# A change to a kernel

A Trainium2 kernel in Tile. Each change is traced through the code before it is run; then its result is given, and at the end why.

## The inputs

From the reference program:

~~~python
kernel_name = 'mk_perceiver_d1_seqx_r2_5fee95'
~~~

The reference program's inputs, by name, type and shape:

~~~text
x: float32 [32, 64, 512]
ctx_1024: float32 [32, 1601, 512]
mask_BxS2_bk0: bool [32, 1601]
L0_xattn_rms_scale: float32 [512]
L0_xattn_q_w: float32 [4, 512, 128]
L0_xattn_kv_w: float32 [2, 1, 512, 128]
L0_xattn_out_w: float32 [4, 128, 512]
L0_attn_WQ: float32 [512, 512]
L0_attn_WK: float32 [512, 512]
L0_attn_WV: float32 [512, 512]
L0_attn_WO: float32 [512, 512]
L0_ffn_W_fc: float32 [2048, 512]
L0_ffn_ln_w: float32 [2048]
L0_ffn_ln_b: float32 [2048]
L0_ffn_W_proj: float32 [512, 2048]
~~~

## The kernel

This version passes the check below. Parts that the changes do not touch are left out, as marked.

~~~python
from contextlib import ExitStack
import numpy as np
import concourse.bass as bass
import concourse.tile as tile
from concourse import mybir
from concourse._compat import with_exitstack
from concourse.masks import make_identity
F32 = mybir.dt.float32
I32 = mybir.dt.int32
F32R = mybir.dt.float32r
U8 = mybir.dt.uint8
AF = mybir.ActivationFunctionType
ALU = mybir.AluOpType
AX = mybir.AxisListType
PSUM = bass.MemoryType.PSUM
P = 128
B, T, D = 32, 64, 512
S = 1601
NT = B * T // P
DC = D // P
NH, HD = 4, 128
MASK_FILL = -2.3819763e38
HEADS, DK = 16, 32
CAUSAL_FILL = -3.0e38
FF = 2048
GT = 4
GT = 4
FC = FF // P
# ... lines 29 to 38 stand in the diff
def perceiver_kernel(ctx: ExitStack, tc: tile.TileContext, a: dict, out: bass.AP):
    nc = tc.nc
    x_in = a["x"].rearrange("b t d -> (b t) d")
    out2 = out.rearrange("b t d -> (b t) d")
    mem = a["ctx_1024"]
    const = ctx.enter_context(tc.tile_pool(name="const", bufs=1))
    xpool = ctx.enter_context(tc.tile_pool(name="xres", bufs=1))
    small = ctx.enter_context(tc.tile_pool(name="small", bufs=4))
    norm = ctx.enter_context(tc.tile_pool(name="norm", bufs=2))
    ident = const.tile([P, P], F32, name="ident")
    make_identity(nc, ident)
    ones = const.tile([P, P], F32, name="ones")
    nc.vector.memset(ones, 1.0)
    neghalf = const.tile([P, HEADS], F32, name="neghalf")
    nc.vector.memset(neghalf, -0.5)
    xs = [xpool.tile([P, D], F32, tag=f"x{t}", name=f"x{t}") for t in range(NT)]
    bank = const.tile([P, 4, FF], F32, name="bank")
    attention_weights = {
        k: bank[:, i].rearrange("p (c d) -> p c d", d=D) for i, k in enumerate(("WQ", "WK", "WV", "WO"))
    }
    qT_all = bank.rearrange("p c (s h t) -> p (c s) h t", h=NH, t=T)
    def centred(src, gain, eps, name):
        stats = small.tile([P, 6], F32, tag="stats", name=f"stats_{name}")
        nc.vector.bn_stats(stats, src)
        mv = small.tile([P, 2], F32, tag="mv", name=f"mv_{name}")
        nc.vector.bn_aggr(mv, stats)
        rs = small.tile([P, 1], F32, tag="rs", name=f"rs_{name}")
        nc.vector.tensor_scalar(rs, mv[:, 1:2], gain, eps, ALU.mult, ALU.add)
        nc.gpsimd.tensor_tensor(rs, rs, neghalf[:, 0:1], ALU.pow)
        xn = norm.tile([P, D], F32, tag="xn", name=f"xn_{name}")
        nc.vector.tensor_scalar(xn, src, mv[:, 0:1], rs, ALU.subtract, ALU.mult)
        return xn
    H = HD // 2
    wkv = const.tile([P, DC, 2, HD], F32, name="wkv")
    wo = const.tile([P, NH, D], F32, name="wo")
    turned_probs = wo.rearrange("p h (k q) -> p (h k) q", q=P)
    ints = const.tile([1, B + 1], I32, name="ints")
    with ExitStack() as st:
        q1 = st.enter_context(tc.tile_pool(name="q1", bufs=1))
        q2 = st.enter_context(tc.tile_pool(name="q2", bufs=2))
        q4 = st.enter_context(tc.tile_pool(name="q4", bufs=4))
        qs_t = st.enter_context(tc.tile_pool(name="qs_t", bufs=2, space=PSUM))
        qs_q = st.enter_context(tc.tile_pool(name="qs_q", bufs=4, space=PSUM))
        qs_r = st.enter_context(tc.tile_pool(name="qs_r", bufs=1, space=PSUM))
        wq = q1.tile([P, DC, NH, HD], F32, name="wq")
        scale1 = q1.tile([P, DC], F32, name="scale1")
        qcos = q1.tile([P, T], F32, name="qcos")
# ... lines 86 to 92 stand in the diff
            nc.sync.dma_start(raws[t], x_in[t * P : (t + 1) * P, :])
        nc.scalar.dma_start(scale1, a["rms"])
        fetch(0)
        for h in range(NH):
            (nc.sync if h % 2 else nc.scalar).dma_start(
                wq[:, :, h, :], a["L0_xattn_q_w"][h].rearrange("(c p) h -> p c h", p=P)
            )
        fetch(1)
        nc.scalar.dma_start(m8, a["maskE"])
        nc.sync.dma_start(qcos, a["qcos"])
        nc.sync.dma_start(qsin, a["qsin"])
        nc.scalar.dma_start(table, a["rank"])
        nc.scalar.dma_start(steps, a["steps"])
        fetch(2)
        fetch(3)
# ... lines 108 to 111 left out
        nc.scalar.dma_start(wo, a["L0_xattn_out_w"].rearrange("n h d -> h n d"))
        nc.vector.tensor_scalar(scale1, scale1, 1.0, None, ALU.add)
        def query_input(g):
            xT = q2.tile([P, DC, 2 * P], F32, tag="xT", name=f"xT_{g}")
            for i in range(2):
                t = 2 * g + i
                xn = centred(raws.pop(t), 1.0 + 1e-6, 1e-11, f"q{t}")
                tp = qs_t.tile([P, DC, P], F32, tag="tp", name=f"tpq_{t}")
                for c in range(DC):
                    nc.tensor.transpose(tp[:, c, :], xn[:, c * P : (c + 1) * P], ident)
                nc.scalar.copy(xT[:, :, i * P : (i + 1) * P], tp)
                if t + 4 < NT:
                    fetch(t + 4)
            return xT
        def queries(g, xT):
            for h in range(NH):
                ps = qs_q.tile([P, 4, T], F32, tag="q", name=f"q_{g}_{h}")
                for c in range(DC):
                    nc.tensor.matmul(
                        ps.rearrange("p b t -> p (b t)"),
                        wq[:, c, h, :],
                        xT[:, c, :],
                        start=(c == 0),
                        stop=(c == DC - 1),
                    )
                t = q2.tile([P, 4, T], F32, tag="rt", name=f"rtq_{g}_{h}")
                u = q2.tile([P, 4, T], F32, tag="ru", name=f"ruq_{g}_{h}")
                wide = lambda v: v.unsqueeze(1).to_broadcast([v.shape[0], 4, T])
                nc.vector.tensor_tensor(t[:H], ps[H:], wide(qsin[H:]), ALU.mult)
                nc.vector.tensor_tensor(t[H:], ps[:H], wide(qsin[:H]), ALU.mult)
                nc.vector.tensor_tensor(u, ps, wide(qcos), ALU.mult)
                nc.gpsimd.tensor_tensor(qT_all[:, 4 * g : 4 * g + 4, h, :], u, t, ALU.add)
# ... lines 144 to 158 stand in the diff
            nc.vector.tensor_tensor(own, key, table[:, 1], ALU.mult)
            mine = q1.tile([B, 1], F32, name="mine")
            nc.vector.tensor_reduce(mine, own, AX.X, ALU.add)
            above = q1.tile([B, B], F32, name="above")
            nc.vector.tensor_scalar(above, key, mine, None, ALU.is_gt)
            rank = q1.tile([B, 1], F32, name="rank")
            nc.vector.tensor_reduce(rank, above, AX.X, ALU.add)
            here = q1.tile([B, B], F32, name="here")
            nc.vector.tensor_scalar(here, table[:, 2], rank, None, ALU.is_equal)
            placed = qs_r.tile([P, 2, B], F32, tag="r", name="placed")
            nc.tensor.matmul(placed[:1, 0], mine, here, start=True, stop=True)
            nc.tensor.matmul(placed[:1, 1], table[:, 3, 0:1], here, start=True, stop=True)
            fits = q1.tile([1, 2, B], F32, name="fits")
            nc.vector.tensor_tensor(fits[:, 0], placed[:1, 0], table[:1, 4], ALU.is_lt)
            nc.vector.tensor_scalar(fits[:, 1], placed[:1, 0], float(B), None, ALU.is_ge)
            fit = q1.tile([1, 1], F32, name="fit")
            nc.vector.tensor_reduce(fit, fits.rearrange("p k b -> p (k b)"), AX.X, ALU.min)
# ... lines 176 to 178 left out
        for c in range(DC):
            (nc.gpsimd if c % 2 else nc.vector).tensor_scalar(
                wq[:, c], wq[:, c], scale1[:, c : c + 1], None, ALU.mult
            )
        for g in range(B // 4):
            after = query_input(g + 1) if g + 1 < B // 4 else None
            queries(g, xT)
            if g == 0:
                ranks()
                for c in range(DC):
                    nc.gpsimd.tensor_scalar(
                        wkv[:, c], wkv[:, c], scale1[:, c : c + 1], None, ALU.mult
                    )
            xT = after
    def load_attention_weights():
        for k, w in attention_weights.items():
            nc.sync.dma_start(w, a[f"L0_attn_{k}"].rearrange("(c p) d -> p c d", p=P))
    def sequence(i, engine=mybir.EngineType.SP):
        return nc.values_load(
            ints[:, i : i + 1],
            engines=[engine],
            min_val=0,
            max_val=B - 1,
            skip_runtime_bounds_check_because="a permutation of the sequences, made by ranking them",
        )
    def cross_last():
# ... lines 205 to 398 stand in the diff
        cw = st.enter_context(tc.tile_pool(name="cw", bufs=1))
        ctp = st.enter_context(tc.tile_pool(name="ctp", bufs=3))
        natp = st.enter_context(tc.tile_pool(name="natp", bufs=3))
        lgp = st.enter_context(tc.tile_pool(name="lgp", bufs=10))
        p3 = st.enter_context(tc.tile_pool(name="p3", bufs=3))
        p2 = st.enter_context(tc.tile_pool(name="p2", bufs=2))
        p1 = st.enter_context(tc.tile_pool(name="p1", bufs=1))
        ps_kv = st.enter_context(tc.tile_pool(name="ps_kv", bufs=3, space=PSUM))
        ps_lg = st.enter_context(tc.tile_pool(name="ps_lg", bufs=2, space=PSUM))
        ps_m = st.enter_context(tc.tile_pool(name="ps_m", bufs=2, space=PSUM))
        ps_e = st.enter_context(tc.tile_pool(name="ps_e", bufs=1, space=PSUM))
        H = HD // 2
        cts, nats, msqs, rstds = {}, {}, {}, {}
        kTs, vTs, vs, lgs, mxs, encTs = {}, {}, {}, {}, {}, {}
        def load_wide(b, k):
            s0, w = SPANS[k]
            ct = ctp.tile([P, DC, SPANS[-1][1]], F32, tag="ct", name=f"ct_{b}_{k}")
            src = a["ctxT"][b].rearrange("(c p) s -> p c s", p=P)
            nc.sync.dma_start(ct[:, :, :w], src[:, :, s0 : s0 + w])
            cts[b, k] = ct
        def load_long(b, c0):
            ids = range(c0, min(NC, c0 + 2))
            nat = natp.tile([P, 2, D], F32, tag="nat", name=f"nat_{b}_{c0}")
            if rows(ids[-1]) == P:
                src = mem[b, c0 * P : (ids[-1] + 1) * P, :]
                nc.sync.dma_start(nat, src.rearrange("(c p) d -> p c d", p=P))
            else:
                nc.sync.dma_start(nat[: rows(c0), 0, :], mem[b, c0 * P : S, :])
            nats[b, c0] = nat
        def squares(b, c0):
            if c0 == 0:
                msqs[b] = small.tile([P, NC], F32, tag="msq", name=f"msq_{b}")
                rstds[b] = small.tile([P, NC], F32, tag="rstd", name=f"rstd_{b}")
            nat = nats.pop((b, c0))
            for j, c in enumerate(range(c0, min(NC, c0 + 2))):
                n = rows(c)
                sq = p1.tile([P, D], F32, tag="sq", name=f"sq_{b}_{c}")
                nc.scalar.activation(
                    sq[:n], nat[:n, j, :], AF.Square, accum_out=msqs[b][:n, c : c + 1]
                )
        def inverse_rms(b, c0, c1):
            n = rows(c1 - 1) if c1 - c0 == 1 else P
            m, r = msqs[b][:n, c0:c1], rstds[b][:n, c0:c1]
            nc.vector.tensor_scalar(r, m, 1.0 / D, 1e-6, ALU.mult, ALU.add)
            nc.gpsimd.tensor_tensor(r, r, neghalf[:n, : c1 - c0], ALU.pow)
        load_wide(0, 0)
        kcos = cw.tile([P, S], F32, name="kcos")
        ksin = cw.tile([P, S], F32, name="ksin")
        nc.scalar.dma_start(kcos, a["kcos"])
        nc.scalar.dma_start(ksin, a["ksin"])
# ... lines 449 to 451 left out
        for t in range(NT):
            nc.scalar.dma_start(xs[t], x_in[t * P : (t + 1) * P, :])
        m8 = cw.tile([P, B, NC], U8, name="m8")
        nc.scalar.dma_start(m8, a["maskT"])
        bias = cw.tile([P, B, NC], F32, name="bias")
        nc.gpsimd.tensor_scalar(bias, m8, -1.0, -MASK_FILL, ALU.add, ALU.mult)
        def keys(b, k):
            s0, w = SPANS[k]
            if k == 0:
                kTs[b] = p2.tile([P, S], F32, tag="kT", name=f"kT_{b}")
            ps = ps_kv.tile([P, 512], F32, tag="kv", name=f"pk_{b}_{k}")
            for c in range(DC):
                nc.tensor.matmul(
                    ps[:, :w], wkv[:, c, 0], cts[b, k][:, c, :w], start=(c == 0), stop=(c == DC - 1)
                )
            t = p2.tile([P, SPANS[-1][1]], F32, tag="rt", name=f"rt_{b}_{k}")
            u = p2.tile([P, SPANS[-1][1]], F32, tag="ru", name=f"ru_{b}_{k}")
            at = slice(s0, s0 + w)
# ... lines 470 to 473 left out
        def values(b, k):
            w = SPANS[k][1]
            if k == 0:
                vs[b] = p2.tile([P, NC, HD], F32, tag="v", name=f"v_{b}")
            ct = cts.pop((b, k))
            ps = ps_kv.tile([P, 512], F32, tag="kv", name=f"pv_{b}_{k}")
# ... lines 480 to 486 left out
        def values_turned(b, k):
            vT, v, r = vTs.pop((b, k)), vs[b], rstds[b]
            tp = ps_m.tile([P, 4, HD], F32, tag="mm", name=f"vt_{b}_{k}")
# ... lines 490 to 505 left out
        def logits(b):
            qT = qT_all[:, b].rearrange("p h t -> p (h t)")
            kT, r = kTs.pop(b), rstds.pop(b)
            mx = p2.tile([P, 2, NQ], F32, tag="mx", name=f"mx_{b}")
            lgs[b] = []
            for c0 in range(0, NC, 2):
                ps = ps_lg.tile([P, 2, NQ], F32, tag="lg", name=f"ps_{b}_{c0}")
                lg = lgp.tile([P, 2, NQ], F32, tag="lg", name=f"lg_{b}_{c0}")
                ids = range(c0, min(NC, c0 + 2))
                for j, c in enumerate(ids):
                    n = rows(c)
                    nc.tensor.matmul(
                        ps[:n, j, :], kT[:, c * P : c * P + n], qT, start=True, stop=True
                    )
                for j, c in enumerate(ids):
                    n = rows(c)
                    nc.vector.tensor_scalar(
                        lg[:n, j, :],
                        ps[:n, j, :],
                        r[:n, c : c + 1],
                        bias[:n, b, c : c + 1],
                        ALU.mult,
                        ALU.add,
                    )
                n, m = rows(ids[-1]), len(ids)
                if c0 == 2:
                    nc.vector.tensor_tensor(mx, lgs[b][0], lg, ALU.max)
                elif c0 > 2:
                    nc.vector.tensor_tensor(mx[:n, :m], mx[:n, :m], lg[:n, :m], ALU.max)
                lgs[b].append(lg)
            nc.vector.tensor_tensor(mx[:, 0], mx[:, 0], mx[:, 1], ALU.max)
            mxs[b] = mx
        def exponentials(b):
            mx = mxs.pop(b)
            tp = ps_m.tile([P, 2, P], F32, tag="mm", name=f"mt_{b}")
            for j in range(2):
                nc.tensor.transpose(tp[:, j, :], mx[:, 0, j * P : (j + 1) * P], ident)
            top = small.tile([P, 2], F32, tag="top", name=f"top_{b}")
            nc.vector.tensor_reduce(top, tp, AX.X, ALU.max)
            diag = p1.tile([P, 2, P], F32, tag="diag", name=f"diag_{b}")
            for j in range(2):
                nc.vector.tensor_scalar(diag[:, j, :], ident, top[:, j : j + 1], None, ALU.mult)
            mb = ps_m.tile([P, NQ], F32, tag="mm", name=f"mb_{b}")
            nc.tensor.matmul(mb, ones, diag.rearrange("p j q -> p (j q)"), start=True, stop=True)
            for i, lg in enumerate(lgs[b]):
                m = min(2, NC - 2 * i)
                n = rows(2 * i + m - 1)
                part = lg[:n, :m]
                nc.vector.tensor_tensor(
                    part, part, mb[:n].unsqueeze(1).to_broadcast([n, m, NQ]), ALU.subtract
                )
                nc.scalar.activation(part, part, AF.Exp)
        def attend(b):
            lg, v = lgs.pop(b), vs.pop(b)
            enc = ps_e.tile([P, NQ], F32, tag="enc", name=f"enc_{b}")
            for c in range(NC):
                n = rows(c)
                nc.tensor.matmul(
                    enc, v[:n, c, :], lg[c // 2][:n, c % 2, :], start=(c == 0), stop=(c == NC - 1)
                )
            tot = p2.tile([P, 2, NQ], F32, tag="tot", name=f"tot_{b}")
            nc.gpsimd.tensor_tensor(tot, lg[0], lg[1], ALU.add)
            for i in range(2, len(lg)):
                m = min(2, NC - 2 * i)
                n = rows(2 * i + m - 1)
                nc.gpsimd.tensor_tensor(tot[:n, :m], tot[:n, :m], lg[i][:n, :m], ALU.add)
            nc.gpsimd.tensor_tensor(tot[:, 0], tot[:, 0], tot[:, 1], ALU.add)
            sums = ps_m.tile([P, NQ], F32, tag="mm", name=f"sums_{b}")
            nc.tensor.matmul(sums, ones, tot[:, 0], start=True, stop=True)
            inv = p2.tile([P, NQ], F32, tag="inv", name=f"inv_{b}")
            nc.vector.reciprocal(inv, sums)
            t, s = b // 2, b % 2
            if s == 0:
                encTs[t] = p2.tile([P, NH, P], F32, tag="encT", name=f"encT_{t}")
            nc.vector.tensor_tensor(
                encTs[t][:, :, s * T : (s + 1) * T],
                enc.rearrange("p (h t) -> p h t", h=NH),
                inv.rearrange("p (h t) -> p h t", h=NH),
                ALU.mult,
            )
        def cross_out(t):
            encT = encTs.pop(t)
            o = ps_m.tile([P, D], F32, tag="mm", name=f"xo_{t}")
            for h in range(NH):
                nc.tensor.matmul(
                    o, encT[:, h, :], wo[:, h, :], start=(h == 0), stop=(h == NH - 1)
                )
            nc.vector.tensor_tensor(xs[t], o, xs[t], ALU.add)
# ... lines 594 to 649 left out
            tot = psum.tile([P, D], F32, tag="mm", name=f"abstot_{name}")
# ... lines 651 to 667 left out
    def self_attention(wf, raw):
        st = ExitStack()
        aw = st.enter_context(tc.tile_pool(name="aw", bufs=1))
        p2 = st.enter_context(tc.tile_pool(name="a2", bufs=2))
        ps_m = st.enter_context(tc.tile_pool(name="as_m", bufs=3, space=PSUM))
# ... lines 673 to 693 left out
                tp = ps_m.tile([P, DC, P], F32, tag="mm", name=f"atp_{g}_{t}")
# ... lines 695 to 705 left out
                ps = ps_m.tile([P, GT * P], F32, tag="mm", name=f"a{w}_{g}_{m}")
# ... lines 707 to 718 left out
                ps = ps_m.tile([P, D], F32, tag="mm", name=f"aV_{g}_{i}")
# ... lines 720 to 762 left out
        def mix(g, t, s, V):
            pT = turned_probs
            for m in range(DC):
                tp = ps_m.tile([P, 4, P], F32, tag="mm", name=f"aptp_{g}_{t}_{m}")
                for r in range(4):
                    nc.tensor.transpose(tp[:, r, :], s[:, r, m, :], ident)
                eng = nc.vector.tensor_copy if m % 2 else nc.scalar.copy
# ... lines 770 to 784 left out
        def self_out(g, t, oT):
            ps = ps_m.tile([P, D], F32, tag="mm", name=f"aout_{g}_{t}")
# ... lines 787 to 793 left out
        for _ in heads(0, xT):
# ... lines 795 to 799 left out
        for i in range(NT):
            g, t = i // GT, i % GT
            if t == 0 and g + 1 < NT // GT:
                steps = heads(g + 1, xT)
# ... lines 804 to 821 left out
    def feed_forward(wf, p_ready, p_quarter, store):
        st = ExitStack()
# ... lines 824 to 827 left out
        ps_m = st.enter_context(tc.tile_pool(name="fs_m", bufs=2, space=PSUM))
        ps_t = st.enter_context(tc.tile_pool(name="fs_t", bufs=2, space=PSUM))
# ... lines 830 to 836 left out
        def hidden(t):
            xn = centred(xs[t], 1.0, 1e-5, f"f{t}")
            tp = ps_t.tile([P, DC, P], F32, tag="tp", name=f"ftp_{t}")
# ... lines 840 to 846 left out
            for k in range(4):
                cols = slice(k * D, (k + 1) * D)
                ps = ps_m.tile([P, D], F32, tag="mm", name=f"fh_{t}_{k}")
# ... lines 850 to 867 left out
        def turned(g, c, hs):
            tp = ps_t.tile([P, GT, P], F32, tag="tp", name=f"htp_{g}_{c}")
            for t in range(GT):
                nc.tensor.transpose(tp[:, t, :], hs[t][:, c * P : (c + 1) * P], ident)
            hT = wo[:, c % 4].rearrange("p (t q) -> p t q", q=P)
            nc.scalar.activation(
                hT, tp, AF.Identity, scale=lnw[:, c : c + 1], bias=lnb[:, c : c + 1]
            )
            hi = ft.tile([P, GT, P], F32R, tag="hTh", name=f"hTh_{g}_{c}")
            lo = ft.tile([P, GT, P], F32R, tag="hTl", name=f"hTl_{g}_{c}")
            halves(hi, lo, hT)
# ... lines 879 to 883 left out
        for g in range(NT // GT):
            after = []
            ys = [ps_y.tile([P, D], F32, tag="y", name=f"y_{g}_{t}") for t in range(GT)]
            ahead = [turned(g, 0, hs), turned(g, 1, hs)]
            for c in range(FC):
                if c + 2 < FC:
                    ahead.append(turned(g, c + 2, hs))
                parts = ahead.pop(0)
                for t in range(GT):
                    for i, part in enumerate(parts):
                        nc.tensor.matmul(
                            ys[t],
                            part[:, t, :],
# ... lines 897 to 900 left out
                if c in (0, 4, 8, 11) and g + 1 < NT // GT:
                    after.append(hidden((g + 1) * GT + len(after)))
            for t in range(GT):
                i = g * GT + t
                nc.vector.tensor_tensor(xs[i], ys[t], xs[i], ALU.add)
# ... lines 906 to 908 left out
    fits = nc.values_load(
# ... lines 910 to 912 left out
        skip_runtime_bounds_check_because="the result of a comparison",
# ... lines 914 to 919 left out
    def store_ranked(t):
        for i in (2 * t, 2 * t + 1):
            half = slice(i % 2 * T, i % 2 * T + T)
            put = nc.sync.dma_start(
                out[bass.ds(sequence(i), 1)].rearrange("b t d -> (b t) d"), xs[t][half, :]
            ).ins
            tc.declare_no_dep(put, group="stores", reason="each sequence is stored once, by its rank")
            tc.add_to_no_dep_group("stores", put)
    def store_plain(t):
        nc.sync.dma_start(out2[t * P : (t + 1) * P, :], xs[t])
    with tc.If(fits > 0) as ways:
        cross_last()
        rest(store_ranked)
    with ways.Else():
        cross_all()
        rest(store_plain)
def rotary(positions):
    half = HD // 2
    freq = np.float32(2.0 / HD) * np.arange(half, dtype=np.float32)
    timescale = np.float32(10000.0) ** freq
# ... lines 940 to 947 stand in the diff
    t[:, 1] = np.eye(B)
    t[:, 2] = ORDER
    t[:, 3] = np.arange(B)[:, None]
    t[:, 4] = B * (np.array(CAP) + 1)
    return t
def constants():
    kc, ks = rotary(np.arange(S))
    qc, qs = rotary(S + np.arange(T))
    q, k = np.arange(P)[:, None], np.arange(P)[None, :]
    seen = (q // T == k // T) & (k <= q)
    made = {
        "kcos": kc.T,
        "ksin": ks.T,
# ... lines 961 to 970 stand in the diff
    import concourse.bacc as bacc
    from concourse.bass_utils import run_bass_kernel_spmd
    given = {n: np.asarray(v) for n, v in inputs.items()}
    arrays = {n: given[n] for n in (
        "x", "ctx_1024", "L0_xattn_q_w", "L0_xattn_kv_w", "L0_xattn_out_w",
        "L0_attn_WQ", "L0_attn_WK", "L0_attn_WV", "L0_attn_WO",
    )}
    arrays["ctxT"] = given["ctx_1024"].transpose(0, 2, 1)
    padded = np.pad(given["mask_BxS2_bk0"], ((0, 0), (0, NC * P - S)))
    arrays["maskT"] = padded.reshape(B, NC, P).transpose(2, 0, 1)
    ends = np.pad(given["mask_BxS2_bk0"], ((0, 0), (NC * P - S, 0)))
    arrays["maskE"] = ends.reshape(B, NC, P)[:, ::-1].transpose(2, 0, 1)
    arrays["mask"] = given["mask_BxS2_bk0"]
    arrays["rms"] = given["L0_xattn_rms_scale"].reshape(DC, P).T
    arrays["W_fcT"] = given["L0_ffn_W_fc"].T
    arrays["W_projT"] = given["L0_ffn_W_proj"].T
    arrays["ln_w"] = given["L0_ffn_ln_w"].reshape(FC, P).T
    arrays["ln_b"] = given["L0_ffn_ln_b"].reshape(FC, P).T
    arrays.update(constants())
    arrays = {n: np.ascontiguousarray(v) for n, v in arrays.items()}
    nc = bacc.Bacc("TRN2", target_bir_lowering=False, num_devices=1)
    aps = {
        n: nc.dram_tensor(f"in_{n}_dram", v.shape, mybir.dt.from_np(v.dtype), kind="ExternalInput").ap()
        for n, v in arrays.items()
    }
    out = nc.dram_tensor("out_0_dram", (B, T, D), F32, kind="ExternalOutput").ap()
# ... lines 997 to 1000 left out
~~~

## The check

Each version is built for the chip and then run in the instruction-level simulator with its race detector on. The run must end, and the outputs must be finite and agree with the reference within bounds. A version can fail by a data race, a semaphore race, a deadlock, NaN or inf, wrong values, a read of memory that it has not written, or a refusal by the build. The simulator fills memory that was never written with NaN and refuses most reads of bytes that still belong to an earlier tile. Tile gives a tile its slot at its first write; tiles of one tag take their slots in the order in which the code first writes them, while other ready work may be reordered; a deadlock over slots is found when the kernel is built. The race detector takes semaphore waits and drains, with what follows from them, as order. Queue order serves between TensorE's matmuls and transposes, except in the row-tile case below; on another engine it does not order a compute instruction's write after an earlier compute instruction's read, whatever the distance. It also counts as data races, when nothing orders them, two engines on one PSUM bank and 32-partition quadrant, reads included; two matmuls from different row tiles of one tiling mode into one bank and quadrant; and two Pool instructions in which different Q7 cores both read or both write the same 16 partitions, the cores being counted from each operand's start partition. A wait on an engine's compute instruction covers its earlier compute instructions. Most reads of SBUF or PSUM bytes last written under another tensor's name are refused, padding included.

## Change 1, to the kernel above

~~~diff
--- before.py
+++ after.py
@@ -29,10 +29,24 @@
 NC = -(-S // P)
 NQ = NH * T
 SPANS = [(0, 3 * P), (3 * P, 3 * P), (6 * P, 3 * P), (9 * P, S - 9 * P)]
-CAPS = [4] * 5 + [3] * 14 + [2] * 9 + [1] * 4
-ORDER = [r for pair in zip(range(B // 2), range(B - 1, 0, -1)) for r in pair]
-CAP = [CAPS[r] for r in ORDER]
-WIN = max(CAPS)
+HALVES = [7] * 4 + [6] * 7 + [5] * 6 + [4] * 5 + [3] * 5 + [2] * 4 + [1]
+def paired():
+    order = []
+    for odd in (1, 0):
+        of = [r for r in range(B) if HALVES[r] % 2 == odd]
+        half = len(of) // 2
+        order += [(of[k], of[-1 - k]) for k in range(half)]
+    kinds = [(HALVES[r], HALVES[q]) for r, q in order]
+    turn = [(7, 1), (7, 3), (5, 3), (5, 5), (6, 4), (4, 4), (6, 2)]
+    return [r for kind in turn for pair, k in zip(order, kinds) if k == kind for r in pair]
+ORDER = paired()
+CAP = [HALVES[r] for r in ORDER]
+PAIRS = list(zip(CAP[::2], CAP[1::2]))
+WIN = max(map(sum, PAIRS)) // 2
+WHOLE = [(7, 1), (7, 3), (5, 5), (6, 4), (6, 2)]
+PART = {(5, 3): (7, 3), (4, 4): (6, 4)}
+TABLE = [WHOLE.index(PART.get(k, k)) for k in PAIRS]
+SKIP = [(sum(PART.get(k, k)) - sum(k)) // 2 for k in PAIRS]
 def rows(c):
     return min(P, S - c * P)
 @with_exitstack
@@ -86,7 +100,7 @@
         qsin = q1.tile([P, T], F32, name="qsin")
         m8 = q1.tile([P, B, NC], U8, name="m8")
         table = q1.tile([B, 5, B], F32, name="table")
-        steps = q1.tile([B, NC], F32, name="steps")
+        steps = q1.tile([B, 2, NC], F32, name="steps")
         raws = {}
         def fetch(t):
             raws[t] = q4.tile([P, D], F32, tag="xraw", name=f"xraw_{t}")
@@ -144,15 +158,27 @@
         def ranks():
             mf = q1.tile([P, B, NC], F32, name="mf")
             nc.vector.tensor_copy(mf, m8)
-            count = qs_r.tile([P, B, NC], F32, tag="r", name="count")
-            flat = lambda v: v.rearrange("p b c -> p (b c)")
-            nc.tensor.matmul(flat(count[:B]), ones[:, :B], flat(mf), start=True, stop=True)
-            tiles = q1.tile([B, B, NC], F32, name="tiles")
-            nc.vector.scalar_tensor_tensor(
-                tiles, count[:B], 0.0, steps.unsqueeze(1).to_broadcast([B, B, NC]), ALU.is_gt, ALU.mult
-            )
+            halves = q1.tile([B, B, 2, NC], F32, name="halves")
+            for k in range(2):
+                part = slice(k * T, (k + 1) * T)
+                count = qs_r.tile([P, B, NC], F32, tag="r", name=f"count_{k}")
+                nc.tensor.matmul(
+                    count[:B].rearrange("p b c -> p (b c)"),
+                    ones[part, :B],
+                    mf[part].rearrange("p b c -> p (b c)"),
+                    start=True,
+                    stop=True,
+                )
+                nc.vector.scalar_tensor_tensor(
+                    halves[:, :, k],
+                    count[:B],
+                    0.0,
+                    steps[:, k].unsqueeze(1).to_broadcast([B, B, NC]),
+                    ALU.is_gt,
+                    ALU.mult,
+                )
             need = q1.tile([B, B], F32, name="need")
-            nc.vector.tensor_reduce(need, tiles, AX.X, ALU.max)
+            nc.vector.tensor_reduce(need, halves.rearrange("p b k c -> p b (k c)"), AX.X, ALU.max)
             key = q1.tile([B, B], F32, name="key")
             nc.vector.scalar_tensor_tensor(key, need, float(B), table[:, 0], ALU.mult, ALU.add)
             own = q1.tile([B, B], F32, name="own")
@@ -205,194 +231,255 @@
         st = ExitStack()
         late2 = st.enter_context(tc.tile_pool(name="late2", bufs=2))
         late3 = st.enter_context(tc.tile_pool(name="late3", bufs=3))
-        ctp = st.enter_context(tc.tile_pool(name="ctp", bufs=3))
-        natp = st.enter_context(tc.tile_pool(name="natp", bufs=3))
         p1 = st.enter_context(tc.tile_pool(name="p1", bufs=1))
         p2 = st.enter_context(tc.tile_pool(name="p2", bufs=2))
         p3 = st.enter_context(tc.tile_pool(name="p3", bufs=3))
-        ps_lg = st.enter_context(tc.tile_pool(name="ps_lg", bufs=1, space=PSUM))
+        natp = st.enter_context(tc.tile_pool(name="natp", bufs=6))
+        ps_lg = st.enter_context(tc.tile_pool(name="ps_lg", bufs=2, space=PSUM))
         ps_pt = st.enter_context(tc.tile_pool(name="ps_pt", bufs=2, space=PSUM))
-        ps_e = st.enter_context(tc.tile_pool(name="ps_e", bufs=1, space=PSUM))
-        ps_m = st.enter_context(tc.tile_pool(name="ps_m", bufs=1, space=PSUM))
+        ps_m = st.enter_context(tc.tile_pool(name="ps_m", bufs=2, space=PSUM))
         ps_kv = st.enter_context(tc.tile_pool(name="ps_kv", bufs=2, space=PSUM))
-        kcos = p1.tile([P, WIN, HD], F32, name="kcos4")
-        ksin = p1.tile([P, WIN, HD], F32, name="ksin4")
-        cts, nats, m8s, biases, rstds, kns, vs, krs, kTs = {}, {}, {}, {}, {}, {}, {}, {}, {}
-        qss, probs, encTs = {}, {}, {}
-        def load(i):
-            v, c = sequence(i), CAP[i]
-            at = slice(S - c * P, S)
-            ct = ctp.tile([P, DC, WIN * P], F32, tag="ct", name=f"ct_{i}")
-            src = a["ctxT"][bass.ds(v, 1)].rearrange("b (c p) s -> p (b c) s", p=P)
-            nc.sync.dma_start(ct[:, :, : c * P], src[:, :, at])
-            cts[i] = ct
-            for j in range(0, c, 2):
-                n = min(2, c - j)
-                nat = natp.tile([P, 2, D], F32, tag="nat", name=f"nat_{i}_{j}")
-                src = mem[bass.ds(v, 1), S - (c - j) * P : S - (c - j - n) * P, :]
-                nc.sync.dma_start(nat[:, :n], src.rearrange("b (c p) d -> p (b c) d", p=P))
-                nats[i, j] = nat
-            m8s[i] = p3.tile([P, WIN * P], U8, tag="m8", name=f"m8_{i}")
-            nc.sync.dma_start(
-                m8s[i][:, : c * P], a["mask"][bass.ds(v, 1), at].to_broadcast([P, c * P])
+        N = WIN * P
+        cts, nats, m8s, biases, mss, rstds, kvs, krs, kTs = {}, {}, {}, {}, {}, {}, {}, {}, {}
+        qss, probs, tops, tots, encTs, tabs = {}, {}, {}, {}, {}, {}
+        def tiles(p):
+            return sum(PAIRS[p]) // 2
+        def parts(p):
+            n, m = PAIRS[p]
+            return (0, n * T), (n * T, m * T)
+        def load(p):
+            vals = [sequence(2 * p + s) for s in range(2)]
+            ct = p2.tile([P, DC, N], F32, tag="ct", name=f"ct_{p}")
+            m8 = p3.tile([P, N], U8, tag="m8", name=f"m8_{p}")
+            for j in range(tiles(p)):
+                nats[p, j] = natp.tile([P, D], F32, tag="nat", name=f"nat_{p}_{j}")
+            for s, (v, (at, n)) in enumerate(zip(vals, parts(p))):
+                src = a["ctxT"][bass.ds(v, 1)].rearrange("b (c p) s -> p (b c) s", p=P)
+                nc.sync.dma_start(ct[:, :, at : at + n], src[:, :, S - n :])
+                done = 0
+                while done < n:
+                    j, row = divmod(at + done, P)
+                    w = min(P - row, n - done)
+                    src = mem[bass.ds(v, 1), S - n + done : S - n + done + w, :]
+                    nc.sync.dma_start(
+                        nats[p, j][row : row + w, :], src.rearrange("b s d -> (b s) d")
+                    )
+                    done += w
+                nc.sync.dma_start(
+                    m8[:, at : at + n], a["mask"][bass.ds(v, 1), S - n :].to_broadcast([P, n])
+                )
+                nc.sync.dma_start(
+                    xs[p][s * T : (s + 1) * T, :], a["x"][bass.ds(v, 1)].rearrange("b t d -> (b t) d")
+                )
+            cts[p], m8s[p] = ct, m8
+            kind, tabs[p] = TABLE[p], None
+            if p and kind == TABLE[p - 1]:
+                tabs[p] = tabs[p - 1]
+            else:
+                tabs[p] = p2.tile([P, 2, WIN, HD], F32, tag="tab", name=f"tab_{kind}")
+                nc.sync.dma_start(tabs[p], a["ktables"][kind])
+        def fetch_queries(p):
+            qs = late2.tile([P, 2, NQ], F32, tag="qs", name=f"qs_{p}")
+            for s in range(2):
+                v = sequence(2 * p + s)
+                nc.sync.dma_start(
+                    qs[:, s], qT_all[:, bass.ds(v, 1)].rearrange("p b h t -> p (b h t)")
+                )
+            qss[p] = qs
+        def square(p, j):
+            if j == 0:
+                mss[p] = small.tile([P, WIN], F32, tag="ms", name=f"ms_{p}")
+            sq = p1.tile([P, D], F32, tag="sq", name=f"sq_{p}_{j}")
+            nc.scalar.activation(
+                sq, nats.pop((p, j)), AF.Square, accum_out=mss[p][:, j : j + 1]
             )
-            t, half = i // 2, slice(i % 2 * T, i % 2 * T + T)
-            nc.sync.dma_start(xs[t][half, :], a["x"][bass.ds(v, 1)].rearrange("b t d -> (b t) d"))
-        def fetch_queries(i):
-            v = sequence(i)
-            qs = late3.tile([P, NQ], F32, tag="qs", name=f"qs_{i}")
-            nc.sync.dma_start(qs, qT_all[:, bass.ds(v, 1)].rearrange("p b h t -> p (b h t)"))
-            qss[i] = qs
-        def squares(i):
-            c = CAP[i]
-            ms = small.tile([P, WIN], F32, tag="ms", name=f"ms_{i}")
-            r = small.tile([P, WIN], F32, tag="rstd", name=f"rstd_{i}")
-            for j in range(c):
-                nat = nats[i, j // 2 * 2]
-                sq = p1.tile([P, D], F32, tag="sq", name=f"sq_{i}_{j}")
-                nc.scalar.activation(
-                    sq, nat[:, j % 2, :], AF.Square, accum_out=ms[:, j : j + 1]
-                )
-            nc.vector.tensor_scalar(r[:, :c], ms[:, :c], 1.0 / D, 1e-6, ALU.mult, ALU.add)
-            nc.gpsimd.tensor_tensor(r[:, :c], r[:, :c], neghalf[:, :c], ALU.pow)
-            rstds[i] = r
-            bias = p3.tile([P, WIN * P], F32, tag="bias", name=f"bias_{i}")
+        def inverse_rms(p):
+            n = tiles(p)
+            r = small.tile([P, WIN], F32, tag="rstd", name=f"rstd_{p}")
+            nc.vector.tensor_scalar(r[:, :n], mss.pop(p)[:, :n], 1.0 / D, 1e-6, ALU.mult, ALU.add)
+            nc.gpsimd.tensor_tensor(r[:, :n], r[:, :n], neghalf[:, :n], ALU.pow)
+            rstds[p] = r
+            bias = p2.tile([P, N], F32, tag="bias", name=f"bias_{p}")
             nc.gpsimd.tensor_scalar(
-                bias[:, : c * P], m8s.pop(i)[:, : c * P], -1.0, -MASK_FILL, ALU.add, ALU.mult
+                bias[:, : n * P], m8s.pop(p)[:, : n * P], -1.0, -MASK_FILL, ALU.add, ALU.mult
             )
-            biases[i] = bias
-        def project(i, j):
+            biases[p] = bias
+        def project(p, j):
             if j == 0:
-                kns[i] = p2.tile([P, WIN, HD], F32, tag="kn", name=f"kn_{i}")
-                vs[i] = late3.tile([P, WIN, HD], F32, tag="v", name=f"v_{i}")
-            ps = ps_kv.tile([P, 2, HD], F32, tag="kv", name=f"kv_{i}_{j}")
+                kvs[p] = late3.tile([P, WIN, 2, HD], F32, tag="kv", name=f"kv_{p}")
+            ps = ps_kv.tile([P, 2, HD], F32, tag="kv", name=f"kvp_{p}_{j}")
             for c in range(DC):
                 nc.tensor.matmul(
                     ps.rearrange("p k h -> p (k h)"),
-                    cts[i][:, c, j * P : (j + 1) * P],
+                    cts[p][:, c, j * P : (j + 1) * P],
                     wkv[:, c].rearrange("p k h -> p (k h)"),
                     start=(c == 0),
                     stop=(c == DC - 1),
                 )
-            r = rstds[i][:, j : j + 1]
-            nc.scalar.activation(kns[i][:, j, :], ps[:, 0], AF.Copy, scale=r)
-            nc.scalar.activation(vs[i][:, j, :], ps[:, 1], AF.Copy, scale=r)
-        def rotate(i):
-            c = CAP[i]
-            kn = kns.pop(i)[:, :c]
-            co, si = kcos[:, WIN - c :], ksin[:, WIN - c :]
-            u = p1.tile([P, WIN, HD], F32, tag="ru", name=f"ru_{i}")
-            t = p1.tile([P, WIN, HD], F32, tag="rt", name=f"rt_{i}")
-            kr = p2.tile([P, WIN, HD], F32, tag="kr", name=f"kr_{i}")
-            nc.gpsimd.tensor_tensor(u[:, :c], kn, co, ALU.mult)
-            nc.vector.tensor_tensor(t[:, :c, :H], kn[:, :, H:], si[:, :, H:], ALU.mult)
-            nc.vector.tensor_tensor(t[:, :c, H:], kn[:, :, :H], si[:, :, :H], ALU.mult)
-            nc.gpsimd.tensor_tensor(kr[:, :c], u[:, :c], t[:, :c], ALU.add)
-            krs[i] = kr
-        def turn_keys(i):
-            c, kr = CAP[i], krs.pop(i)
-            tp = ps_m.tile([P, WIN * P], F32, tag="mm", name=f"kt_{i}")
-            for j in range(c):
-                nc.tensor.transpose(tp[:, j * P : (j + 1) * P], kr[:, j, :], ident)
-            kTs[i] = p2.tile([P, WIN * P], F32, tag="kT", name=f"kT_{i}")
-            nc.vector.tensor_copy(kTs[i][:, : c * P], tp[:, : c * P])
-        def logits(i):
-            n, qs, kT, bias = CAP[i] * P, qss.pop(i), kTs.pop(i), biases.pop(i)
-            ps = ps_lg.tile([P, 2, WIN * P], F32, tag="lg", name=f"lgp_{i}")
-            pr = late3.tile([P, 2, WIN * P], F32, tag="pr", name=f"pr_{i}")
+            nc.scalar.activation(kvs[p][:, j], ps, AF.Copy, scale=rstds[p][:, j : j + 1])
+        def rotate(p):
+            n, at = tiles(p), SKIP[p]
+            kn = kvs[p][:, :n, 0]
+            co, si = (tabs[p][:, k, at : at + n] for k in range(2))
+            t = p1.tile([P, WIN, HD], F32, tag="rt", name=f"rt_{p}")
+            kr = p2.tile([P, WIN, HD], F32, tag="kr", name=f"kr_{p}")
+            nc.gpsimd.tensor_tensor(kr[:, :n], kn, co, ALU.mult)
+            nc.vector.tensor_tensor(t[:, :n, :H], kn[:, :, H:], si[:, :, H:], ALU.mult)
+            nc.vector.tensor_tensor(t[:, :n, H:], kn[:, :, :H], si[:, :, :H], ALU.mult)
+            nc.gpsimd.tensor_tensor(kr[:, :n], kr[:, :n], t[:, :n], ALU.add)
+            krs[p] = kr
+        def turn_keys(p):
+            n, kr = tiles(p), krs.pop(p)
+            kT = p2.tile([P, N], F32, tag="kT", name=f"kT_{p}")
+            for j0 in range(0, n, 4):
+                m = min(4, n - j0)
+                tp = ps_m.tile([P, 4 * P], F32, tag="mm", name=f"kt_{p}_{j0}")
+                for j in range(m):
+                    nc.tensor.transpose(tp[:, j * P : (j + 1) * P], kr[:, j0 + j, :], ident)
+                nc.vector.tensor_copy(kT[:, j0 * P : (j0 + m) * P], tp[:, : m * P])
+            kTs[p] = kT
+        def logits(p, s):
+            if s == 0:
+                probs[p] = late3.tile([P, 2, N], F32, tag="pr", name=f"pr_{p}")
+                tops[p] = small.tile([P, 2, 2], F32, tag="top", name=f"top_{p}")
+            at, n = parts(p)[s]
+            cols = slice(at, at + n)
             for k in range(2):
+                ps = ps_lg.tile([P, 512], F32, tag="lg", name=f"lgp_{p}_{s}_{k}")
                 nc.tensor.matmul(
-                    ps[:, k, :n], qs[:, k * P : (k + 1) * P], kT[:, :n], start=True, stop=True
-                )
-            top = small.tile([P, 2], F32, tag="top", name=f"top_{i}")
-            tot = small.tile([P, 2], F32, tag="tot", name=f"tot_{i}")
-            for k in range(2):
+                    ps[:, :n],
+                    qss[p][:, s, k * P : (k + 1) * P],
+                    kTs[p][:, cols],
+                    start=True,
+                    stop=True,
+                )
                 nc.vector.tensor_tensor_reduce(
-                    pr[:, k, :n],
-                    ps[:, k, :n],
-                    bias[:, :n],
+                    probs[p][:, k, cols],
+                    ps[:, :n],
+                    biases[p][:, cols],
                     1.0,
                     CAUSAL_FILL,
                     ALU.add,
                     ALU.max,
-                    top[:, k : k + 1],
-                )
-            nc.vector.tensor_scalar(top, top, -1.0, None, ALU.mult)
+                    tops[p][:, s, k : k + 1],
+                )
+            nc.vector.tensor_scalar(tops[p][:, s], tops[p][:, s], -1.0, None, ALU.mult)
+        def exponentials(p, s):
+            if s == 0:
+                tots[p] = small.tile([P, 2, 2], F32, tag="tot", name=f"tot_{p}")
+            at, n = parts(p)[s]
             for k in range(2):
+                part = probs[p][:, k, at : at + n]
                 nc.scalar.activation(
-                    pr[:, k, :n],
-                    pr[:, k, :n],
+                    part,
+                    part,
                     AF.Exp,
-                    bias=top[:, k : k + 1],
-                    accum_out=tot[:, k : k + 1],
-                )
-            nc.vector.reciprocal(tot, tot)
-            for k in range(2):
-                nc.vector.tensor_scalar(
-                    pr[:, k, :n], pr[:, k, :n], tot[:, k : k + 1], None, ALU.mult
-                )
-            probs[i] = pr
-        def turn_probs(i):
-            c, pr = CAP[i], probs.pop(i)
-            pT = late2.tile([P, WIN, NQ], F32, tag="pT", name=f"pT_{i}")
-            for j in range(0, c, 2):
-                n = min(2, c - j)
-                tp = ps_pt.tile([P, 2, NQ], F32, tag="pt", name=f"pt_{i}_{j}")
-                for l in range(n):
+                    bias=tops[p][:, s, k : k + 1],
+                    accum_out=tots[p][:, s, k : k + 1],
+                )
+        def normalise(p):
+            nc.vector.reciprocal(tots[p], tots[p])
+            for s, (at, n) in enumerate(parts(p)):
+                for k in range(2):
+                    part = probs[p][:, k, at : at + n]
+                    nc.vector.tensor_scalar(part, part, tots[p][:, s, k : k + 1], None, ALU.mult)
+        def turn_probs(p):
+            n, pr = tiles(p), probs.pop(p)
+            pT = late2.tile([P, WIN, NQ], F32, tag="pT", name=f"pT_{p}")
+            for j in range(0, n, 2):
+                m = min(2, n - j)
+                tp = ps_pt.tile([P, 2, NQ], F32, tag="pt", name=f"pt_{p}_{j}")
+                for l in range(m):
                     at = slice((j + l) * P, (j + l + 1) * P)
                     for k in range(2):
                         nc.tensor.transpose(tp[:, l, k * P : (k + 1) * P], pr[:, k, at], ident)
-                eng = nc.scalar.copy if j else nc.vector.tensor_copy
-                eng(pT[:, j : j + n], tp[:, :n])
+                eng = nc.vector.tensor_copy if j == 2 else nc.scalar.copy
+                eng(pT[:, j : j + m], tp[:, :m])
             return pT
-        def attend(i, pT):
-            c, v = CAP[i], vs.pop(i)
-            enc = ps_e.tile([P, NQ], F32, tag="enc", name=f"enc_{i}")
-            for j in range(c):
-                nc.tensor.matmul(enc, v[:, j, :], pT[:, j, :], start=(j == 0), stop=(j == c - 1))
-            t, s = i // 2, i % 2
-            if s == 0:
-                encTs[t] = late2.tile([P, NH, P], F32, tag="encT", name=f"encT_{t}")
-            nc.scalar.copy(
-                encTs[t][:, :, s * T : (s + 1) * T], enc.rearrange("p (h t) -> p h t", h=NH)
-            )
-        def cross_out(t):
-            encT = encTs.pop(t)
-            o = ps_m.tile([P, D], F32, tag="mm", name=f"xo_{t}")
+        def attend(p, pT):
+            kv = kvs.pop(p)
+            encT = late2.tile([P, NH, 2, T], F32, tag="encT", name=f"encT_{p}")
+            encs = [ps_m.tile([P, NQ], F32, tag="mm", name=f"enc_{p}_{s}") for s in range(2)]
+            for s, (at, n) in enumerate(parts(p)):
+                done = 0
+                while done < n:
+                    j, row = divmod(at + done, P)
+                    w = min(P - row, n - done)
+                    nc.tensor.matmul(
+                        encs[s],
+                        kv[row : row + w, j, 1],
+                        pT[row : row + w, j],
+                        start=(done == 0),
+                        stop=(done + w == n),
+                    )
+                    done += w
+            for s in range(2):
+                nc.scalar.copy(encT[:, :, s], encs[s].rearrange("p (h t) -> p h t", h=NH))
+            encTs[p] = encT
+        def cross_out(p):
+            encT = encTs.pop(p)
+            o = ps_m.tile([P, D], F32, tag="mm", name=f"xo_{p}")
             for h in range(NH):
                 nc.tensor.matmul(
-                    o, encT[:, h, :], wo[:, h, :], start=(h == 0), stop=(h == NH - 1)
-                )
-            nc.vector.tensor_tensor(xs[t], o, xs[t], ALU.add)
+                    o,
+                    encT[:, h].rearrange("p s t -> p (s t)"),
+                    wo[:, h, :],
+                    start=(h == 0),
+                    stop=(h == NH - 1),
+                )
+            nc.vector.tensor_tensor(xs[p], o, xs[p], ALU.add)
         load(0)
-        nc.sync.dma_start(kcos, a["kcos4"])
-        nc.sync.dma_start(ksin, a["ksin4"])
         load(1)
-        squares(0)
-        for i in range(B + 2):
-            if i + 2 < B:
-                load(i + 2)
-            if i < B:
-                fetch_queries(i)
-                for j in range(CAP[i] - 1):
-                    project(i, j)
-            if 0 < i <= B:
-                turn_keys(i - 1)
-            if i < B:
-                project(i, CAP[i] - 1)
-                cts.pop(i)
-                rotate(i)
-            if i + 1 < B:
-                squares(i + 1)
-            pT = turn_probs(i - 2) if i > 1 else None
-            if 0 < i <= B:
-                logits(i - 1)
-            if i > 1:
-                attend(i - 2, pT)
-            if i > 2 and i % 2:
-                cross_out((i - 3) // 2)
-            if i == B - 1:
-                load_attention_weights()
+        for j in range(tiles(0)):
+            square(0, j)
+        inverse_rms(0)
+        for p in range(NT + 2):
+            now, last, old = p < NT, 0 < p <= NT, p > 1
+            n = tiles(p) if now else 0
+            ahead = tiles(p + 1) if p + 1 < NT else 0
+            def step(j):
+                project(p, j)
+                if j < ahead:
+                    square(p + 1, j)
+            if now:
+                fetch_queries(p)
+                if p == NT - 1:
+                    load_attention_weights()
+                for j in range(n - 2):
+                    step(j)
+                    if j == 0 and p > 2:
+                        cross_out(p - 3)
+            if last:
+                turn_keys(p - 1)
+            if p >= NT:
+                cross_out(p - 3)
+            if now:
+                step(n - 2)
+            if last:
+                logits(p - 1, 0)
+            if old:
+                pT = turn_probs(p - 2)
+            if last:
+                exponentials(p - 1, 0)
+                logits(p - 1, 1)
+            if now:
+                step(n - 1)
+                cts.pop(p)
+                for j in range(n, ahead):
+                    square(p + 1, j)
+                if p + 2 < NT:
+                    load(p + 2)
+                if ahead:
+                    inverse_rms(p + 1)
+            if last:
+                exponentials(p - 1, 1)
+            if old:
+                attend(p - 2, pT)
+            if last:
+                normalise(p - 1)
+            if now:
+                rotate(p)
+        cross_out(NT - 1)
         st.close()
     def cross_all():
         st = ExitStack()
@@ -940,8 +1027,10 @@
     rad = positions.astype(np.float32)[:, None] / timescale
     cos, sin = np.cos(rad), np.sin(rad)
     return np.concatenate([cos, cos], 1), np.concatenate([sin, -sin], 1)
-def by_tile(table):
-    return table[S - WIN * P :].reshape(WIN, P, HD).transpose(1, 0, 2)
+def rotations(k):
+    at = np.concatenate([np.arange(S - n * T, S) for n in k])
+    t = np.stack(rotary(at)).reshape(2, -1, P, HD).transpose(2, 0, 1, 3)
+    return np.pad(t, ((0, 0), (0, 0), (0, WIN - t.shape[2]), (0, 0)))
 def ranking_table():
     t = np.zeros((B, 5, B))
     t[:, 0] = B - 1 - np.arange(B)
@@ -961,10 +1050,9 @@
         "qcos": qc.T * HD**-0.5,
         "qsin": qs.T * HD**-0.5,
         "cmask": np.where(seen, 0.0, CAUSAL_FILL),
-        "kcos4": by_tile(kc),
-        "ksin4": by_tile(ks),
+        "ktables": np.stack([rotations(k) for k in WHOLE]),
         "rank": ranking_table(),
-        "steps": np.tile(np.arange(1, NC + 1), (B, 1)),
+        "steps": np.tile([2 * np.arange(1, NC + 1), 2 * np.arange(1, NC + 1) - 1], (B, 1, 1)),
     }
     return {n: np.ascontiguousarray(v, dtype=np.float32) for n, v in made.items()}
 def kernel(**inputs):
~~~

### Trace

1. Hunks in order.
- Constants: `HALVES`, `ORDER`, `PAIRS`, `WIN`, `TABLE`, `SKIP`; capacities now count 64-key halves.
- `steps` becomes `[B, 2, NC]`.
- `ranks`: two 64-row matmuls `count_0`, `count_1` (tag `r`, one bank), new tile `halves`.
- `cross_last` pools: `natp` 6 slots, `ct` moved to `p2`; PSUM `ps_lg`, `ps_pt`, `ps_m`, `ps_kv` at 2 each, `ps_e` removed.
- `cross_last` stages now work per pair; tags `tab`, `kv`, `qs`, `pr`, `pT`, `encT`; `attend` issues 64-row matmuls; new loop of 18 trips.
- Host: `rotations`, `ktables`, new `steps`.

2. Constants by hand. Odd ranks 0-3, 11-16, 22-26, 31 pair to (7,1), (7,3)×3, (5,3)×2, (5,5)×2. Even ranks pair to (6,2)×4, (6,4)×3, (4,4). All seven kinds are in `turn`, giving 16 pairs. Tiles per pair: 4,5,5,5,4,4,5,5,5,5,5,4,4,4,4,4. `WIN` = 5, `N` = 640. `TABLE` = 0,1,1,1,1,1,2,2,3,3,3,3,4,4,4,4. `SKIP` is 1 for p = 4, 5, 11. Table (7,3) holds positions S-448..S, then S-192..S; skipping 128 leaves S-320..S, then S-192..S, which is what (5,3) needs. (6,4) less 128 gives 256 + 256 for (4,4). `at + n` never exceeds 5.

3. Ranking values. `maskE` chunk c = 0 is the last 128 keys, and partitions 64-127 are its later half. k = 0 (partitions 0-63) needs 2(c+1) halves, k = 1 needs 2(c+1)-1; the host `steps` has exactly these rows, shape (32, 2, 13). Both `halves[:, :, k]` are written before the reduce. The bound `B * (CAP + 1)` is in halves as well. The lines that fill `ints` are left out.

4. Do `count_0` (rows 0-63) and `count_1` (rows 64-127) collide in the one `qs_r` bank? The Trainium skill, "PSUM — Partial Sum Buffer", states that TensorE writes from different row tiles into one bank and quadrant need software ordering. With `bufs=1`, `count_1` gets the slot only after `count_0` is released, which follows the VectorE `scalar_tensor_tensor` reading `count[:B]`, and that read waited on the first matmul. A semaphore chain lies between the two. The output is 416 fp32, 1664 bytes; both operands start on the same partition.

5. PSUM space. `lg` 2048 B, `pt` 2048 B, `mm` 2048 B, `kv` 1024 B padded to a bank: 2+2+2+2 = 8 banks. Logit widths are at most 448. Each PSUM tile has one reading engine: `lg`, `kt` and `xo` VectorE, `kvp` and `enc` ScalarE, `pt` one engine per tile.

6. SBUF space per partition. New: `late2` 2×9216 = 18432, `late3` 3×10240 = 30720, `p1` 4608, `p2` 2×23040 = 46080, `p3` 1920, `natp` 12288; sum 114048 against 100864 before. The printed tiles of `cross_all`, which stand over the same outer pools, already sum to about 119 KB (`p2` 47640, `ctp` 21552, `lgp` 20480, `cw` 14888, `natp` 12288, `p1` 3072), so the new branch is the smaller one.

7. `load` coverage. p = 0, parts (0, 448), (448, 64): s = 0 writes `nat` 0-2 whole and rows 0-63 of `nat` 3; s = 1 has `divmod(448, 128)` = (3, 64) and writes rows 64-127. p = 1, s = 1: rows 64-127 of `nat` 3, then `nat` 4 whole. p = 15, (384, 128): whole tiles only. `ct` and `m8` are written on columns 0 to `tiles(p)*128`, the range that `project` and `bias[:, : n * P]` read. Both halves of `xs[p]` are loaded.

8. Can `nat` slots deadlock? `load(0)` takes 4 slots, `load(1)` wants 5 of the remaining 2. `nat_1_2..4` wait on `square(0, 0..2)`, which depend only on the DMAs of `load(0)`. Later, `load(p + 2)` stands after every `square(p + 1, j)`: for p = 0, n = 4, ahead = 5, steps cover j = 0-3 and `range(n, ahead)` covers j = 4. No cycle forms.

9. More tags, live count at first write.
- `ct` (2): `load(p+2)` follows `step(n - 1)`, the last reader of `ct_p`.
- `tab` (2): `tab_2` is loaded in trip 4, `tab_0` ended at `rotate(0)`; `tab_3` in trip 6, `tab_1` ended at `rotate(5)`; `tab_4` in trip 10, `tab_2` ended at `rotate(7)`.
- `qs` (2): p and p-1; p-2 ended in the previous trip.
- `kv` (3): p, p-1, p-2; `attend(p-3)` ran a trip earlier.
- `bias` (2): `inverse_rms(p + 1)` follows `logits(p - 1, 1)`.
- `pr` (3), `kr`, `kT`, `pT`, `encT` (2): at most two live.
- `mm` (2): both `encs` are live together; earlier `kt` and `xo` tiles are freed by VectorE reads that need nothing from this `attend`.
Each slot is freed by work written earlier.

10. `attend`, row tiles. p = 1: `encs[0]` takes three 128-row matmuls and then rows 0-63 of tile 3; `encs[1]` takes rows 64-127 of tile 3 with `start=True`, then tile 4. The two 64-row matmuls are adjacent on TensorE and come from different row tiles. They write `encs[0]` and `encs[1]`, separate tiles: either both are live in different banks, or the second waits for the ScalarE copy of the first. Within one tile only a single 64-row matmul occurs, beside 128-row ones of another tiling mode, which is outside the check's rule. Each group opens with `start=(done == 0)` over all 128 output partitions, so the written-bits are cleared once per bank.

11. `attend`, values. `probs[p][:, k, cols]` holds, for the columns of sequence s, the queries of sequence s. After the transpose, rows 0-63 of the shared tile belong to s = 0 and rows 64-127 to s = 1, matching `kv[row : row + w, j, 1]`. `encT[:, h]` flattened as `(s t)` matches the row order of `xs[p]`. `normalise(p - 1)` closes trip p, ahead of `turn_probs` in trip p+1; both parts together cover all `n*128` columns transposed.

12. Loop ends. `cross_out(p - 3)` runs at j == 0 for p = 3-15 (tiles 0-12), at p = 16, 17 for 13, 14, and after the loop for 15; each follows its `attend`. `load_attention_weights` overwrites `bank` after `fetch_queries(15)`, the last read of `qT_all`, and Tile tracks that write after read on one tile.

13. Operands. Pool instructions in `rotate` and `inverse_rms` use SBUF operands that all start on partition 0, so each core keeps its own partitions; the in-place `kr` add stays on one tracked tile. The `Copy` now moves `[P, 2, HD]` from PSUM on ScalarE with a `[P, 1]` scale, a legal pairing. `tops` and `tots` columns are written by accumulator outputs before their reads. `neghalf` has 16 columns for n ≤ 5.

14. Weighing. No fault followed from the printed lines, and an input that misses the capacities takes the unchanged `cross_all`. The riskiest new access is the pair of adjacent 64-row matmuls in `attend`, closed by `encs = [ps_m.tile(...) for s in range(2)]`; next is `count_1`, closed by `bufs=1` on `qs_r`. The forecast is a pass.

Verdict before the run: it passes the check (chance of passing: 77 in 100).

### Result

The version passed the check. It also gave the right result on a Trainium2 chip.

## Why change 1 passed

A near version failed with a data race:

~~~text
PsumBankConflict: PSUM bank conflict (core 0): PE WRITE(enc_1_1395) and the earlier PE WRITE(enc_1_1395) both use PSUM bank 4, partitions 0-31, and nothing orders them: the earlier instruction is PE instruction #329 and engine PE is only synchronized with PE instructions through #317. PSUM collision: two Tensor Engine matmuls from different row tiles (stationary operands at SBUF partitions 0 and 64, tiling mode 64x128) write the same PSUM bank quadrant (partitions 0-127 and 0-127) without ordering. The PE array runs different row tiles of one tiling mode concurrently; on trn2 this is NRT error 1004 (PSUM_COLLISION) at 4 or more fp32 columns per matmul and silently wrong sums at 1-2 columns.
[cut]
~~~

From that version to this one (the hunks that bear on the fault; 2 others are left out):

~~~diff
--- before.py
+++ after.py
@@ -238,6 +238,5 @@
         ps_lg = st.enter_context(tc.tile_pool(name="ps_lg", bufs=2, space=PSUM))
         ps_pt = st.enter_context(tc.tile_pool(name="ps_pt", bufs=2, space=PSUM))
-        ps_e = st.enter_context(tc.tile_pool(name="ps_e", bufs=1, space=PSUM))
-        ps_m = st.enter_context(tc.tile_pool(name="ps_m", bufs=1, space=PSUM))
+        ps_m = st.enter_context(tc.tile_pool(name="ps_m", bufs=2, space=PSUM))
         ps_kv = st.enter_context(tc.tile_pool(name="ps_kv", bufs=2, space=PSUM))
         N = WIN * P
@@ -400,5 +399,6 @@
         def attend(p, pT):
             kv = kvs.pop(p)
-            enc = ps_e.tile([P, 2, NQ], F32, tag="enc", name=f"enc_{p}")
+            encT = late2.tile([P, NH, 2, T], F32, tag="encT", name=f"encT_{p}")
+            encs = [ps_m.tile([P, NQ], F32, tag="mm", name=f"enc_{p}_{s}") for s in range(2)]
             for s, (at, n) in enumerate(parts(p)):
                 done = 0
@@ -407,5 +407,5 @@
                     w = min(P - row, n - done)
                     nc.tensor.matmul(
-                        enc[:, s],
+                        encs[s],
                         kv[row : row + w, j, 1],
                         pT[row : row + w, j],
@@ -414,8 +414,6 @@
                     )
                     done += w
-            encT = late2.tile([P, NH, 2, T], F32, tag="encT", name=f"encT_{p}")
-            nc.scalar.copy(
-                encT.rearrange("p h s t -> p s h t"), enc.rearrange("p s (h t) -> p s h t", h=NH)
-            )
+            for s in range(2):
+                nc.scalar.copy(encT[:, :, s], encs[s].rearrange("p (h t) -> p h t", h=NH))
             encTs[p] = encT
         def cross_out(p):
~~~

The weakest place is `attend`. A pair such as (7,3) shares key tile 3 between two sequences. The loop then issues two consecutive 64-row matmuls: `kv[row : row + w, j, 1]` at partition 0 for s = 0 and at partition 64 for s = 1.

The deciding rule stands in the message and in the Trainium skill, "PSUM — Partial Sum Buffer", which agree: matmuls from different row tiles of one tiling mode must not write one bank and quadrant unordered, and queue order does not serve.

The near version wrote both into `enc = ps_e.tile([P, 2, NQ], ...)`, which is 2 × 256 × 4 = 2048 bytes, one bank. The message names `enc_1_1395` twice, bank 4, and stationary operands at partitions 0 and 64, which fits p = 1. Disjoint columns `enc[:, s]` did not separate them. Pair 0 has the same pattern; the printed part of the message, which is cut, names only pair 1.

This version holds through `encs = [ps_m.tile([P, NQ], ...) for s in range(2)]` with `ps_m` at `bufs=2`. Each sequence has its own tile, which holds at most one 64-row matmul, and two live tiles take different banks. The kernel before the change was safe because every `attend` matmul in `cross_last` used all 128 rows. The chip run confirms the result separately from the simulator.

The trace in hindsight. Step 10 decided it: it found the adjacent 64-row matmuls of p = 1 and closed them with the separate `encs` tiles, the line that the near version lacks. Step 11 is loose in one phrase: `normalise(p - 1)` does not close trip p, since `rotate(p)` follows it there up to p = 15; the order it needs, ahead of `turn_probs` in trip p+1, holds. The pair tables, the 8 banks and the sums 114048 and 100864 recount correctly.

Step 3 rested on the left-out lines that fill `ints`, and step 14's fallback to `cross_all` on partly left-out lines for `fits`. Step 6 compared with a partial sum of `cross_all`; the build settles the space. The pass also settles the slot counts of steps 8 and 9 and the ordering of `count_0` and `count_1` in step 4. No run of an input that misses the capacities is shown.

To carry over. When a change splits a contraction into 64-row slices starting at partitions 0 and 64, check which PSUM tile each matmul writes: in one tiling mode, different columns of one bank and quadrant still collide, so there each row tile needs its own tile, or a wait or an explicit drain between the two.
